# A change to a kernel

A Trainium2 kernel in Tile for eight cores. Each change is traced through the code before it is run; then its result is given, and at the end why.

## The inputs

From the reference program:

~~~python
kernel_name = 'mk_xattn_seq_d1_seqx_r4_669047'
~~~

The reference program's inputs, by name, type and shape, before any split over the cores:

~~~text
x: bfloat16 [32, 256, 320]
ctx_2048: bfloat16 [32, 120, 512]
fside_S_0: bfloat16 [256]
L0_xattn_W_q: bfloat16 [320, 320]
L0_xattn_W_k: bfloat16 [512, 320]
L0_xattn_W_v: bfloat16 [512, 320]
L0_xattn_W_k_ip: bfloat16 [512, 320]
L0_xattn_W_v_ip: bfloat16 [512, 320]
L0_xattn_W_out: bfloat16 [320, 320]
L0_xattn_b_out: bfloat16 [320]
~~~

## The kernel

This version passes the check below.

~~~python
import numpy as np
import concourse.bass as bass
from concourse import mybir
from concourse.kernels.custom_comms.operand import get_peer_info
from concourse.libnrt import PhysicalAddress, logical_to_physical_core_id
AF = mybir.ActivationFunctionType
ALU = mybir.AluOpType
AX = mybir.AxisListType
BF = mybir.dt.bfloat16
F32 = mybir.dt.float32
NB, S, C, T, TX, E, H = 4, 256, 320, 120, 116, 512, 20
def input_shard_spec():
    c = ("core_a", "core_b", "hbm")
    return {"x": (c, None, None), "ctx_2048": (c, None, None)}
def _const_tables():
    p = np.arange(128)
    tab = np.zeros((128, 34), np.float32)
    for hl in range(8):
        tab[:, hl * 4 : 4 + hl * 4] = (p // 16 == hl)[:, None]
    tab[:, 32] = (p % 32) < 16
    tab[:, 33] = (p % 32) >= 16
    return tab
def kernel(tc, ins, outs):
    nc = tc.nc
    x, ctx, fs = ins["x"], ins["ctx_2048"], ins["fside_S_0"]
    wq, wk, wv = ins["L0_xattn_W_q"], ins["L0_xattn_W_k"], ins["L0_xattn_W_v"]
    wki, wvi = ins["L0_xattn_W_k_ip"], ins["L0_xattn_W_v_ip"]
    wo, bo = ins["L0_xattn_W_out"], ins["L0_xattn_b_out"]
    out = outs[0]
    tab_d = nc.inline_tensor(_const_tables(), name="tab")
    ET = mybir.EngineType
    LO, HI = float(2.0**-60), float(2.0**60)
    LAST = NB - 1
    with (
        tc.sbuf_pool(name="const", bufs=1) as cp,
        tc.sbuf_pool(name="pp", bufs=10) as ppool,
        tc.sbuf_pool(name="small", bufs=2) as sm,
        tc.psum_pool(name="psS", bufs=2) as psS,
        tc.psum_pool(name="psU", bufs=2) as psU,
        tc.psum_pool(name="psW", bufs=2) as psW,
    ):
        tab = cp.tile([128, 34], F32, name="tabs")
        hm = tab[:, 0:32]
        idn = cp.tile([128, 128], BF, name="idn")
        ones = cp.tile([128, 128], BF, name="ones")
        xs = cp.tile([128, 8, 384], BF, name="xs")
        ctxs = cp.tile([128, NB, E], BF, name="ctxs")
        Wq = cp.tile([128, 3, 384], BF, name="Wq")
        Wk = cp.tile([128, 4, 384], BF, name="Wk")
        Wv = cp.tile([128, 4, C], BF, name="Wv")
        Wki = cp.tile([128, 4, 384], BF, name="Wki")
        Wvi = cp.tile([128, 4, 384], BF, name="Wvi")
        Wo = cp.tile([128, 3, C], BF, name="Wo")
        Wpc = cp.tile([128, NB, C], BF, name="Wpc")
        bob = cp.tile([128, C], BF, name="bob")
        msk = cp.tile([128, 2], BF, name="msk")
        mh = cp.tile([128, 1], F32, name="mh")
        msk32 = cp.tile([128, 2], F32, name="msk32")
        xT = cp.tile([128, NB, 3, S], BF, name="xT")
        qT = cp.tile([128, NB, 3, S], BF, name="qT")
        ctxT = cp.tile([128, NB, 4, T], BF, name="ctxT")
        kE = cp.tile([128, NB, 3, TX], BF, name="kE")
        kO = cp.tile([128, NB, 3, TX], BF, name="kO")
        G = cp.tile([128, NB, T], BF, name="G")
        V = cp.tile([128, NB, H, 21], BF, name="V")
        rnip = cp.tile([128, 16], F32, name="rnip")
        ipx = cp.tile([16, E], BF, name="ipx")
        ipT = cp.tile([128, 4, 16], BF, name="ipT")
        kipb = cp.tile([128, 3, NB, 32], BF, name="kipb")
        vipb = cp.tile([128, 3, NB, 80], BF, name="vipb")
        aip = cp.tile([128, NB, 2, 80], F32, name="aip")
        comb = [cp.tile([128, 2, 512], BF, name=f"comb{i}") for i in range(2)]
        res = cp.tile([128, 8, C], BF, name="res")
        gath = cp.tile([128, NB, 7, 2 * C], BF, name="gath")
        rmx = cp.tile([128, 2, 2, H], F32, name="rmx")
        rmn = cp.tile([128, 2, 2, H], F32, name="rmn")
        good = cp.tile([128, 4 * H], BF, name="good")
        goodb = cp.tile([128, 4 * H], BF, name="goodb")
        flag = cp.tile([1, 1], F32, name="flag")
        flags = cp.tile([1, 8], F32, name="flags")
        fsum = cp.tile([1, 1], F32, name="fsum")
        fint = cp.tile([1, 1], mybir.dt.int32, name="fint")
        xsf = xs[:].rearrange("p q c -> p (q c)")[:, 0 : 8 * C]
        res2 = xsf.rearrange("p (q c) -> p q c", c=C)
        gath2 = cp.tile([128, 7, 8 * C], BF, name="gath2")
        def kview(w):
            return w[:, :].rearrange("(k p) c -> p k c", p=128)
        def load_x(b, eng):
            eng.dma_start(
                out=xs[:, 2 * b : 2 * b + 2, 0:C],
                in_=x[b].rearrange("(st p) c -> p st c", p=128),
            )
        nc.scalar.dma_start(out=ctxs[0:T, 0, :], in_=ctx[0])
        load_x(0, nc.sync)
        nc.scalar.dma_start(out=Wk[:, :, 0:C], in_=kview(wk))
        nc.sync.dma_start(out=Wq[:, 0:2, 0:C], in_=kview(wq[0:256, :]))
        nc.sync.dma_start(out=Wq[0:64, 2, 0:C], in_=wq[256:320, :])
        nc.sync.dma_start(out=tab[:], in_=tab_d[:, :])
        nc.scalar.preload_act_table_set("natural_log_exp_and_others")
        warm = cp.tile([128, 512], BF, name="warm")
        nc.vector.memset(warm[:], 0.0)
        nc.gpsimd.memset(idn[:], 0.0)
        nc.gpsimd.affine_select(
            out=idn[:],
            in_=idn[:],
            compare_op=ALU.not_equal,
            fill=1.0,
            base=0,
            pattern=[[-1, 128]],
            channel_multiplier=1,
        )
        nc.vector.memset(xs[:, 0:2, C:384], 0.0)
        nc.vector.memset(Wk[:, :, C:384], 0.0)
        nc.gpsimd.memset(Wq[:, :, C:384], 0.0)
        nc.gpsimd.memset(Wq[64:128, 2, :], 0.0)
        nc.gpsimd.memset(xs[:, 2:8, C:384], 0.0)
        nc.sync.dma_start(out=ctxs[0:T, 1, :], in_=ctx[1])
        load_x(1, nc.sync)
        for b in range(NB):
            nc.sync.dma_start(out=ipx[4 * b : 4 * b + 4, :], in_=ctx[b, TX:T, :])
        nc.sync.dma_start(out=Wki[:, :, 0:C], in_=kview(wki))
        nc.sync.dma_start(out=Wvi[:, :, 0:C], in_=kview(wvi))
        nc.sync.dma_start(out=Wv[:], in_=kview(wv))
        nc.sync.dma_start(out=Wo[:, 0:2, :], in_=kview(wo[0:256, :]))
        nc.sync.dma_start(out=Wo[0:64, 2, :], in_=wo[256:320, :])
        nc.sync.dma_start(out=msk[:], in_=fs[:].rearrange("(st p) -> p st", p=128))
        for b in range(NB):
            nc.sync.dma_start(out=Wpc[80:81, b, :], in_=bo[:].unsqueeze(0))
        for b in (2, 3):
            nc.sync.dma_start(out=ctxs[0:T, b, :], in_=ctx[b])
            load_x(b, nc.sync)
        nc.gpsimd.memset(ones[:], 1.0)
        nc.gpsimd.memset(mh[:], -0.5)
        nc.gpsimd.memset(Wki[:, :, C:384], 0.0)
        nc.gpsimd.memset(Wvi[:, :, C:384], 0.0)
        nc.gpsimd.memset(rmx[:], 1.0)
        nc.gpsimd.memset(rmn[:], 1.0)
        nc.gpsimd.memset(vipb[:], 0.0)
        nc.gpsimd.memset(V[:, :, :, 16:17], 1.0)
        for cb in comb:
            nc.gpsimd.memset(cb[:, :, 320:384], 0.0)
            nc.gpsimd.memset(cb[:, :, 465:512], 0.0)
            nc.gpsimd.memset(cb[:, :, 464:465], 1.0)
        nc.gpsimd.tensor_copy(msk32[:], msk[:])
        def wtile(shape, dt, name):
            return psW.tile(shape, dt, name=name, tag="W")
        def utile(shape, dt, name):
            return psU.tile(shape, dt, name=name, tag="U")
        def prep_ctxT(b):
            ct = wtile([128, 4, 128], BF, "ct")
            for k in range(4):
                nc.tensor.transpose(
                    ct[:, k, 0:T], ctxs[0:T, b, k * 128 : (k + 1) * 128], idn[0:T, 0:T]
                )
            yield
            nc.scalar.copy(ctxT[:, b, :, :], ct[:, :, 0:T])
        def prep_xT(b):
            xt = wtile([128, 3, S], BF, "xt")
            for k in range(3):
                for st in range(2):
                    nc.tensor.transpose(
                        xt[:, k, st * 128 : (st + 1) * 128],
                        xs[:, 2 * b + st, k * 128 : (k + 1) * 128],
                        idn[:],
                    )
            yield
            nc.vector.tensor_copy(xT[:, b, :, :], xt[:])
        def prep_q(b, js, eng="act"):
            qp = wtile([128, 2, S], F32, "qp")
            for i, j in enumerate(js):
                for k in range(3):
                    nc.tensor.matmul(
                        qp[:, i, :],
                        lhsT=Wq[:, k, j * 128 : (j + 1) * 128],
                        rhs=xT[:, b, k, :],
                        start=k == 0,
                        stop=k == 2,
                    )
            yield
            dst = qT[:, b, js[0] : js[-1] + 1, :]
            if eng == "act":
                nc.scalar.mul(dst, qp[:, 0 : len(js), :], 0.25)
            else:
                nc.vector.tensor_scalar(dst, qp[:, 0 : len(js), :], 0.25, None, op0=ALU.mult)
        def prep_kG(b, js=(0, 1, 2), withG=True, split=False):
            kp = wtile([128, 4, 128], F32, "kp")
            n = len(js)
            for i, j in enumerate(js):
                for k in range(4):
                    nc.tensor.matmul(
                        kp[:, i, 0:T],
                        lhsT=Wk[:, k, j * 128 : (j + 1) * 128],
                        rhs=ctxT[:, b, k, :],
                        start=k == 0,
                        stop=k == 3,
                    )
            if withG:
                for k in range(4):
                    nc.tensor.matmul(
                        kp[0:T, 3, 0:T],
                        lhsT=ctxT[:, b, k, :],
                        rhs=ctxT[:, b, k, :],
                        start=k == 0,
                        stop=k == 3,
                    )
            yield
            sj = slice(js[0], js[-1] + 1)
            nc.scalar.mul(kE[:, b, sj, :], kp[:, 0:n, 0:TX], tab[:, 32:33])
            if split:
                nc.vector.tensor_scalar(
                    kO[:, b, sj, :], kp[:, 0:n, 0:TX], tab[:, 33:34], None, op0=ALU.mult
                )
            else:
                nc.scalar.mul(kO[:, b, sj, :], kp[:, 0:n, 0:TX], tab[:, 33:34])
            if withG:
                nc.scalar.copy(G[0:TX, b, :], kp[0:TX, 3, 0:T])
        def prep_vc(b):
            nc.gpsimd.tensor_tensor(
                V[0:TX, b, :, 17:21],
                G[0:TX, b, TX:T].unsqueeze(1).to_broadcast([TX, H, 4]),
                rnip[0:TX, 4 * b : 4 * b + 4].unsqueeze(1).to_broadcast([TX, H, 4]),
                op=ALU.mult,
            )
            yield
        def prep_v(b):
            vp = wtile([128, 512], F32, "vp")
            for k in range(4):
                nc.tensor.matmul(
                    vp[0:TX, 0:C],
                    lhsT=ctxT[:, b, k, 0:TX],
                    rhs=Wv[:, k, :],
                    start=k == 0,
                    stop=k == 3,
                )
            yield
            nc.scalar.copy(
                V[0:TX, b, :, 0:16], vp[0:TX, 0:C].rearrange("p (h d) -> p h d", d=16)
            )
        def prep_rnip():
            junk = sm.tile([16, E], BF, name="junk", bufs=1)
            n2 = sm.tile([16, 1], F32, name="n2", bufs=1)
            nc.scalar.activation(junk[:], ipx[:], AF.Square, accum_out=n2[:])
            rn = sm.tile([16, 1], F32, name="rn", bufs=1)
            nc.vector.tensor_scalar(n2[:], n2[:], 1e-24, None, op0=ALU.max)
            nc.gpsimd.tensor_tensor(rn[:], n2[:], mh[0:16], op=ALU.pow)
            dg = sm.tile([16, 16], F32, name="dg", bufs=1)
            nc.vector.tensor_scalar(
                dg[:], idn[0:16, 0:16], rn[:, 0:1], 0.5, op0=ALU.mult, op1=ALU.mult
            )
            on32 = sm.tile([16, 128], F32, name="on32", bufs=1)
            nc.gpsimd.memset(on32[:], 1.0)
            yield
            rp = wtile([128, 512], F32, "rp")
            nc.tensor.matmul(rp[:, 0:16], lhsT=on32[:], rhs=dg[:], start=True, stop=True)
            yield
            nc.vector.tensor_copy(rnip[:], rp[:, 0:16])
        def prep_ipT():
            it = wtile([128, 4, 16], BF, "it")
            for k in range(4):
                nc.tensor.transpose(
                    it[:, k, :], ipx[:, k * 128 : (k + 1) * 128], idn[0:16, 0:16]
                )
            yield
            nc.vector.tensor_copy(ipT[:], it[:])
        def prep_ip(which):
            W = (Wki, Wvi)[which]
            ip = wtile([128, 512], F32, "ip")
            for j in range(3):
                for k in range(4):
                    nc.tensor.matmul(
                        ip[:, j * 16 : (j + 1) * 16],
                        lhsT=W[:, k, j * 128 : (j + 1) * 128],
                        rhs=ipT[:, k, :],
                        start=k == 0,
                        stop=k == 3,
                    )
            yield
            for j in range(3):
                nh = 8 if j < 2 else 4
                dst = (
                    kipb[:, j, :, 0 : 4 * nh]
                    if which == 0
                    else vipb[:, j, :, 32 * j : 32 * j + 4 * nh]
                )
                nc.vector.tensor_tensor(
                    dst.rearrange("p b (h n) -> p b h n", n=4),
                    ip[:, j * 16 : (j + 1) * 16]
                    .rearrange("p (b n) -> p b n", n=4)
                    .unsqueeze(2)
                    .to_broadcast([128, NB, nh, 4]),
                    hm[:, 0 : 4 * nh]
                    .rearrange("p (h n) -> p h n", n=4)
                    .unsqueeze(1)
                    .to_broadcast([128, NB, nh, 4]),
                    op=ALU.mult,
                )
        def prep_wa(b):
            wp = wtile([128, 512], F32, "wp")
            for j in range(3):
                kk = 128 if j < 2 else 64
                nc.tensor.matmul(
                    wp[0:80, 0:C],
                    lhsT=vipb[0:kk, j, b, :],
                    rhs=Wo[0:kk, j, :],
                    start=j == 0,
                    stop=j == 2,
                )
            for st in range(2):
                for j in range(3):
                    n = 32 if j < 2 else 16
                    o = C + st * 80 + j * 32
                    nc.tensor.matmul(
                        wp[:, o : o + n],
                        lhsT=qT[:, b, j, st * 128 : (st + 1) * 128],
                        rhs=kipb[:, j, b, 0:n],
                        start=True,
                        stop=True,
                    )
            yield
            nc.scalar.copy(Wpc[0:80, b, :], wp[0:80, 0:C])
            nc.scalar.copy(
                aip[:, b, :, :], wp[:, C : C + 160].rearrange("p (s f) -> p s f", s=2)
            )
        def heat(n, mk=None):
            hp = (mk or utile)([128, 512], F32, "hp")
            for _ in range(n):
                nc.tensor.matmul(
                    hp[:], lhsT=warm[:, 0:128], rhs=warm[:], start=True, stop=True
                )
        Pa, Wa, Pt, St, Sp = {}, {}, {}, {}, {}
        def unit_heads(b, u):
            if b < LAST or u == 2:
                u = 4 if b == LAST else u
                return [
                    (4 * u + h, st, (slice(None), h, slice(st * 128, st * 128 + 128)))
                    for h in range(4)
                    for st in range(2)
                ]
            st, r0 = u // 3, 2 * ((u % 3) % 2)
            return [
                (2 * (4 * jj + r0 + i) + pr, st, (slice(None), 2 * i + jj, slice(pr * 128, pr * 128 + 128)))
                for i in range(2)
                for jj in range(2)
                for pr in range(2)
            ]
        def unit_S(b, u):
            sp = psS.tile([128, 2, 2, S], F32, name="sp", tag="S")
            if b < LAST or u == 2:
                uu = 4 if b == LAST else u
                for pr in range(2):
                    for i in range(2):
                        slot = 2 * uu + i
                        j, rg = slot // 4, 32 * (slot % 4)
                        nc.tensor.matmul(
                            sp[0:TX, i, pr, :],
                            lhsT=(kE, kO)[pr][rg : rg + 32, b, j, :],
                            rhs=qT[rg : rg + 32, b, j, :],
                            start=True,
                            stop=True,
                        )
            else:
                st, r0 = u // 3, 2 * ((u % 3) % 2)
                for jj in range(2):
                    for pr in range(2):
                        for i in range(2):
                            rg = 32 * (r0 + i)
                            nc.tensor.matmul(
                                sp[0:TX, i, jj, pr * 128 : pr * 128 + 128],
                                lhsT=(kE, kO)[pr][rg : rg + 32, b, jj, :],
                                rhs=qT[rg : rg + 32, b, jj, st * 128 : st * 128 + 128],
                                start=True,
                                stop=True,
                            )
            Sp[b, u] = sp
        def unit_exp(b, u):
            P = ppool.tile([128, 4, S], BF, name="P")
            po = P[0:TX]
            if b < LAST or u == 2:
                po = po.rearrange("p (i r) s -> p i r s", r=2)
            else:
                po = po.rearrange("p (i r) s -> p i r s", i=2)
            nc.scalar.activation(po, Sp[b, u][0:TX], AF.Exp)
            Pt[b, u] = P
            for h, st, ix in unit_heads(b, u):
                Pa[b, h, st] = P[(slice(0, TX),) + ix[1:]]
        def unit_U(b, u, heads=None):
            P = Pt[b, u]
            W = ppool.tile([128, 4, S], BF, name="W", bufs=9)
            for i in range(2):
                up = psU.tile([128, 2, S], F32, name="up", tag="U")
                nc.tensor.matmul(
                    up[0:TX],
                    lhsT=G[0:TX, b, 0:TX],
                    rhs=P[0:TX, 2 * i : 2 * i + 2, :],
                    start=True,
                    stop=True,
                )
                nc.vector.tensor_tensor(
                    W[0:TX, 2 * i : 2 * i + 2, :],
                    up[0:TX],
                    P[0:TX, 2 * i : 2 * i + 2, :],
                    op=ALU.mult,
                )
            for h, st, ix in heads or unit_heads(b, u):
                Wa[b, h, st] = W[(slice(0, TX),) + ix[1:]]
        def new_stats(b):
            for nm, sh in (("lu", [128, 2, 2, H]), ("rq", [128, 2, H]),
                           ("g", [128, 2, H, 4]), ("gm", [128, 2, H]), ("es", [128, 2, H])):
                St[b, nm] = sm.tile(sh, F32, name=nm)
        def pv_mm(b, pv, st, hs, off=0):
            for h in hs:
                o = h * 22 + off
                nc.tensor.matmul(
                    pv[:, o : o + 21],
                    lhsT=Pa[b, h, st],
                    rhs=V[0:TX, b, h, :],
                    start=True,
                    stop=True,
                )
                nc.tensor.matmul(
                    pv[:, o + 21 : o + 22],
                    lhsT=Wa[b, h, st],
                    rhs=ones[0:TX, 0:1],
                    start=True,
                    stop=True,
                )
        def norms(b, pvv, ss, pool, later=False):
            lu, rq = St[b, "lu"], St[b, "rq"]
            rl, qm = lu[:, 0, ss, :], lu[:, 1, ss, :]
            rq = rq[:, ss, :]
            nc.vector.tensor_scalar(qm, pvv[:, :, :, 21], 1e-38, None, op0=ALU.max)
            if pool:
                nc.gpsimd.tensor_tensor(
                    rq, qm, mh[:].unsqueeze(2).to_broadcast([128, ss.stop - ss.start, H]), op=ALU.pow
                )
            else:
                nc.scalar.activation(rq, qm, AF.Ln)
                nc.scalar.activation(rq, rq, AF.Exp, scale=-0.5)
            nc.vector.reciprocal(rl, pvv[:, :, :, 16])
            def fin():
                nc.vector.scalar_tensor_tensor(
                    rq, in0=rl, scalar=1e12, in1=rq, op0=ALU.mult, op1=ALU.min
                )
            if later:
                return fin
            fin()
        def fin_pv(b, st):
            if st == 0:
                new_stats(b)
                St[b, "pvs"] = sm.tile([128, 2, 440], F32, name="pvs")
            pv = wtile([128, 512], F32, "pv")
            pv_mm(b, pv, st, range(H))
            yield
            nc.scalar.copy(St[b, "pvs"][:, st, :], pv[:, 0:440])
        def fin_pvc(b, h0, h1, sts=(0, 1)):
            if h0 == 0:
                new_stats(b)
                St[b, "pvs"] = sm.tile([128, 2, 440], F32, name="pvs")
            nh = h1 - h0
            pv = wtile([128, 512], F32, "pv")
            for i, st in enumerate(sts):
                pv_mm(b, pv, st, range(h0, h1), (i * nh - h0) * 22)
            yield
            ss = slice(sts[0], sts[-1] + 1)
            nc.scalar.copy(
                St[b, "pvs"][:, ss, h0 * 22 : h1 * 22],
                pv[:, 0 : len(sts) * nh * 22].rearrange("p (s f) -> p s f", s=len(sts)),
            )
        def fin_st1(b, pool=False):
            norms(b, St[b, "pvs"][:].rearrange("p s (h e) -> p s h e", e=22), slice(0, 2), pool)
            if b != LAST - 1:
                check_acc(b)
            yield
        def fin_st2(b, eng):
            lu, rq, g = (St[b, nm] for nm in ("lu", "rq", "g"))
            pvv = St[b, "pvs"][:].rearrange("p s (h e) -> p s h e", e=22)
            eng.tensor_tensor(
                g[:], pvv[:, :, :, 17:21], rq[:].unsqueeze(3).to_broadcast([128, 2, H, 4]), op=ALU.mult
            )
            gf = g[:].rearrange("p s h n -> p s (h n)")
            eng.tensor_tensor(gf, gf, aip[:, b, :, :], op=ALU.add)
            rl = lu[:, 0]
            if b == LAST - 1:
                yield
                rl2 = sm.tile([128, 2, H], F32, name="rl2", bufs=1)
                nc.scalar.copy(rl2[:], rl)
                rl = rl2
            for st in range(2):
                nc.gpsimd.tensor_tensor(
                    comb[b % 2][:, st, 0:C].rearrange("p (h d) -> p h d", d=16),
                    pvv[:, st, :, 0:16],
                    rl[:, st, :].unsqueeze(2).to_broadcast([128, H, 16]),
                    op=ALU.mult,
                )
            yield
        def fin_ch1b(b, eng):
            g, gm = St[b, "g"], St[b, "gm"]
            nc.vector.tensor_reduce(gm[:], g[:], axis=AX.X, op=ALU.max)
            eng.tensor_tensor(
                g[:], g[:], gm[:].unsqueeze(3).to_broadcast([128, 2, H, 4]), op=ALU.subtract
            )
            yield
        def check_acc(b):
            lu = St[b, "lu"]
            nc.vector.tensor_tensor(rmx[:], rmx[:], lu[:], op=ALU.max)
            nc.vector.tensor_tensor(rmn[:], rmn[:], lu[:], op=ALU.min)
        def fin_ch1(b, eng, ss=slice(0, 2)):
            g, gm = St[b, "g"][:, ss], St[b, "gm"][:, ss]
            gf = g.rearrange("p s h n -> p s (h n)")
            eng.tensor_tensor(gf, gf, aip[:, b, ss, :], op=ALU.add)
            yield
            nc.vector.tensor_reduce(gm, g, axis=AX.X, op=ALU.max)
            eng.tensor_tensor(
                g, g, gm.unsqueeze(3).to_broadcast([128, ss.stop - ss.start, H, 4]), op=ALU.subtract
            )
        def fin_ch2(b, eng, ss=slice(0, 2), mid=None):
            n = ss.stop - ss.start
            g, es = St[b, "g"][:, ss], St[b, "es"][:, ss]
            nc.scalar.activation(g, g, AF.Exp)
            nc.vector.tensor_reduce(es, g, axis=AX.X, op=ALU.add)
            nc.vector.reciprocal(es, es)
            if mid:
                mid()
            if eng is nc.vector and n == 1:
                nc.vector.scalar_tensor_tensor(
                    comb[b % 2][:, ss, 384:464].rearrange("p s (h n) -> p s h n", n=4),
                    in0=es.unsqueeze(3).to_broadcast([128, n, H, 4]),
                    scalar=msk32[:, ss],
                    in1=g,
                    op0=ALU.mult,
                    op1=ALU.mult,
                )
                return
            eng.tensor_tensor(
                es, es, msk[:, ss].unsqueeze(2).to_broadcast([128, n, H]), op=ALU.mult
            )
            eng.tensor_tensor(
                comb[b % 2][:, ss, 384:464].rearrange("p s (h n) -> p s h n", n=4),
                g,
                es.unsqueeze(3).to_broadcast([128, n, H, 4]),
                op=ALU.mult,
            )
            yield
        def fin_tp(b, act=False):
            cb = comb[b % 2]
            tp = wtile([128, 2, 4, 128], BF, "tp")
            for st in range(2):
                for k in range(3):
                    nc.tensor.transpose(
                        tp[:, st, k, :], cb[:, st, k * 128 : (k + 1) * 128], idn[:]
                    )
                nc.tensor.transpose(tp[:, st, 3, :], cb[:, st, 384:512], idn[:])
            yield
            ts = sm.tile([128, 2, 4, 128], BF, name="ts")
            (nc.scalar.copy if act else nc.vector.tensor_copy)(ts[:], tp[:])
            St[b, "tsA"] = ts[:, :, 0:3, :]
            St[b, "tsB"] = ts[:, :, 3, :]
        def fin_tph(b, st, act=False, mk=None, hot=0):
            cb = comb[b % 2]
            tp = (mk or wtile)([128, 4, 128], BF, "tph")
            for k in range(4):
                for _ in range(hot if k == 3 else 0):
                    nc.tensor.transpose(tp[:, 3, :], idn[:], idn[:])
                nc.tensor.transpose(tp[:, k, :], cb[:, st, k * 128 : (k + 1) * 128], idn[:])
            yield
            ts = sm.tile([128, 4, 128], BF, name="tsh")
            (nc.scalar.copy if act else nc.vector.tensor_copy)(ts[:], tp[:])
            St[b, "ts", st] = ts
        def fin_tpA(b, sts=(0, 1), act=False, mk=None):
            cb = comb[b % 2]
            tp = (mk or wtile)([128, 2, 3, 128], BF, "tpA")
            for st in sts:
                for k in range(3):
                    nc.tensor.transpose(
                        tp[:, st, k, :], cb[:, st, k * 128 : (k + 1) * 128], idn[:]
                    )
            yield
            if (b, "tsA") not in St or len(sts) == 2:
                St[b, "tsA"] = sm.tile([128, 2, 3, 128], BF, name="tsA", bufs=1)
            ts = St[b, "tsA"]
            ss = slice(sts[0], sts[-1] + 1)
            (nc.scalar.copy if act else nc.vector.tensor_copy)(ts[:, ss], tp[:, ss])
        def fin_tpB(b, sts=(0, 1), act=False, mk=None):
            cb = comb[b % 2]
            tp = (mk or wtile)([128, 2, 128], BF, "tpB")
            for st in sts:
                nc.tensor.transpose(tp[0:81, st, :], cb[:, st, 384:465], idn[:])
            yield
            if (b, "tsB") not in St or len(sts) == 2:
                St[b, "tsB"] = sm.tile([128, 2, 128], BF, name="tsB", bufs=1)
            ts = St[b, "tsB"]
            ss = slice(sts[0], sts[-1] + 1)
            (nc.scalar.copy if act else nc.vector.tensor_copy)(ts[0:81, ss], tp[0:81, ss])
        def fp_res(b, st, fp):
            for k in range(3):
                n = min(128, C - k * 128)
                nc.tensor.matmul(
                    fp[:, k * 128 : k * 128 + n],
                    lhsT=xT[:, b, k, st * 128 : (st + 1) * 128],
                    rhs=idn[:, 0:n],
                    start=k == 0,
                    stop=False,
                )
        def fp_text(b, st, fp, first=False):
            for k in range(3):
                kk = 128 if k < 2 else 64
                nc.tensor.matmul(
                    fp[:, 0:C],
                    lhsT=(
                        St[b, "ts", st][0:kk, k, :]
                        if (b, "ts", st) in St
                        else St[b, "tsA"][0:kk, st, k, :]
                    ),
                    rhs=Wo[0:kk, k, :],
                    start=first and k == 0,
                    stop=False,
                )
        def fp_ip(b, st, fp):
            nc.tensor.matmul(
                fp[:, 0:C],
                lhsT=(
                    St[b, "ts", st][0:81, 3, :]
                    if (b, "ts", st) in St
                    else St[b, "tsB"][0:81, st, :]
                ),
                rhs=Wpc[0:81, b, :],
                start=False,
                stop=True,
            )
        def fin_fp(b, st):
            fp = wtile([128, 512], F32, "fp")
            pool = b == 0
            if not pool:
                fp_res(b, st, fp)
            fp_text(b, st, fp, pool)
            fp_ip(b, st, fp)
            yield
            if pool:
                fpc = sm.tile([128, C], F32, name="fpc", bufs=1)
                nc.scalar.copy(fpc[:], fp[:, 0:C])
                nc.gpsimd.tensor_tensor(
                    res[:, 2 * b + st, :], fpc[:], xs[:, 2 * b + st, 0:C], op=ALU.add
                )
            else:
                nc.scalar.copy(res[:, 2 * b + st, :], fp[:, 0:C])
        def fin_fpx(b, st):
            fp = wtile([128, 512], F32, "fp")
            fp_res(b, st, fp)
            fp_text(b, st, fp)
            fp_ip(b, st, fp)
            yield
            nc.scalar.copy(res2[:, 2 * b + st, :], fp[:, 0:C])
        groups = [list(range(8))]
        def phys_of(arm, r):
            lg = arm.logical - arm.logical % 8 + r
            ph = logical_to_physical_core_id(lg, arm.node_id_4, trn_type="TRN2")
            return PhysicalAddress.from_phys(ph, node_id=arm.node_id_4)
        def exchange(cc, sem, slots, mine, store, first=None):
            for arm in tc.SwitchCoreId([ET.Pool, ET.SP], n=128):
                rank = arm.logical % 8
                root = phys_of(arm, 0)
                if rank == 0:
                    total = 0
                    for r in range(1, 8):
                        src = phys_of(arm, r)
                        total += bin(get_peer_info(src, root).peer_dma_mask).count("1")
                    if first:
                        first()
                    cc.wait_entry_barrier(synchronizes=[slots])
                    cc.wait_inc(sem, total, acquire=[slots])
                    store()
                else:
                    peer = get_peer_info(arm.pa, root)
                    cc.remote_dma(
                        slots[:, rank - 1, :],
                        mine,
                        remote_sem=sem,
                        pid=peer.peer_pid,
                        routing_id=peer.peer_routing_id,
                        dma_engine_mask=peer.peer_dma_mask,
                    )
        def send(cc, b, sts=(0, 1), sem=None):
            ss = slice(sts[0], sts[-1] + 1)
            cs = slice(sts[0] * C, (sts[-1] + 1) * C)
            mine = res[:, 2 * b + sts[0] : 2 * b + sts[-1] + 1, :]
            ob = out.rearrange("(r b) (st p) c -> b p r st c", b=NB, p=128)[b]
            def own():
                nc.sync.dma_start(out=ob[:, 0, ss], in_=mine)
            if b == LAST:
                nc.scalar.dma_start(out=ob[:, 0, ss], in_=mine)
            def store():
                if len(sts) == 1:
                    nc.sync.dma_start(out=ob[:, 1:8, sts[0], :], in_=gath[:, b, :, cs])
                else:
                    for r in range(1, 8):
                        nc.sync.dma_start(
                            out=ob[:, r, ss],
                            in_=gath[:, b, r - 1, cs].rearrange("p (st c) -> p st c", c=C),
                        )
            exchange(
                cc,
                cc.sems[b] if sem is None else cc.sems[sem],
                gath[:, b, :, cs],
                mine.rearrange("p s c -> p (s c)"),
                store,
                own if b < LAST else None,
            )
            yield
        def check_good():
            nc.vector.tensor_scalar(
                goodb[:], rmx[:].rearrange("p a s h -> p (a s h)"), HI, None, op0=ALU.is_le
            )
            nc.vector.scalar_tensor_tensor(
                good[:],
                in0=rmn[:].rearrange("p a s h -> p (a s h)"),
                scalar=LO,
                in1=goodb[:],
                op0=ALU.is_ge,
                op1=ALU.mult,
            )
        def check_mm():
            cq = wtile([128, 512], F32, "cq")
            nc.tensor.matmul(
                cq[0:1, 0 : 4 * H], lhsT=ones[:, 0:1], rhs=good[:], start=True, stop=True
            )
            St["cq"] = cq
        def check_send(cc):
            cq = St["cq"]
            nc.vector.tensor_reduce(flag[:], cq[0:1, 0 : 4 * H], axis=AX.X, op=ALU.add)
            cc.remote_dma_broadcast_einops(
                flags[:], flag[:], remote_sem=cc.sems[NB], repeat="R p f -> S p (R f)"
            )
        def check_recv(cc):
            cc.wait_inc(cc.sems[NB], 16, acquire=[flags[:]])
            nc.vector.tensor_reduce(fsum[:], flags[:], axis=AX.X, op=ALU.add)
            nc.vector.tensor_copy(fint[:], fsum[:])
        def run(t):
            for _ in t:
                pass
        def exact_P(b, u):
            P = ppool.tile([128, 4, S], BF, name="P")
            for st in range(2):
                sl = slice(st * 128, (st + 1) * 128)
                sp = psS.tile([128, 2, 512], F32, name="spx", tag="S")
                for i in range(2):
                    slot = 2 * u + i
                    j, rg = slot // 4, 32 * (slot % 4)
                    for pr in range(2):
                        nc.tensor.matmul(
                            sp[:, i, pr * TX : (pr + 1) * TX],
                            lhsT=qT[rg : rg + 32, b, j, sl],
                            rhs=(kE, kO)[pr][rg : rg + 32, b, j, :],
                            start=True,
                            stop=True,
                        )
                spv = sp[:, :, 0 : 2 * TX].rearrange("p i (r t) -> p i r t", t=TX)
                nm = sm.tile([128, 2, 2], F32, name="nm")
                nc.vector.tensor_reduce(nm[:], spv, axis=AX.X, op=ALU.max)
                nc.vector.tensor_scalar(nm[:], nm[:], -1.0, None, op0=ALU.mult)
                Px = sm.tile([128, 4, TX], BF, name="Px")
                for i in range(2):
                    for r in range(2):
                        nc.scalar.activation(
                            Px[:, 2 * i + r, :], spv[:, i, r, :], AF.Exp, bias=nm[:, i, r : r + 1]
                        )
                pt = wtile([128, 4, 128], BF, "pt")
                for h in range(4):
                    nc.tensor.transpose(pt[0:TX, h, :], Px[:, h, :], idn[:])
                nc.vector.tensor_copy(P[0:TX, :, sl], pt[0:TX])
            Pt[b, u] = P
            heads = [
                (4 * u + h, st, (slice(None), h, slice(st * 128, st * 128 + 128)))
                for h in range(4)
                for st in range(2)
            ]
            for h, st, ix in heads:
                Pa[b, h, st] = P[(slice(0, TX),) + ix[1:]]
            unit_U(b, u, heads)
        def exact_path(cc):
            for b in range(1, NB):
                for st in range(2):
                    St.pop((b, "ts", st), None)
            for b in range(NB):
                for u in range(5):
                    exact_P(b, u)
                for t in (
                    fin_pv(b, 0),
                    fin_pv(b, 1),
                    fin_st1(b, True),
                    fin_st2(b, nc.gpsimd),
                    fin_ch1b(b, nc.gpsimd),
                    fin_ch2(b, nc.gpsimd),
                    fin_tpA(b),
                    fin_tpB(b),
                    fin_fpx(b, 0),
                    fin_fpx(b, 1),
                ):
                    run(t)
            def store():
                ob = out.rearrange("(r b) (st p) c -> p r (b st) c", b=NB, p=128)
                nc.sync.dma_start(out=ob[:, 0], in_=res2)
                for r in range(1, 8):
                    nc.sync.dma_start(
                        out=ob[:, r],
                        in_=gath2[:, r - 1, :].rearrange("p (q c) -> p q c", c=C),
                    )
            exchange(
                cc,
                cc.sems[NB + 1],
                gath2[:],
                xsf,
                store,
            )
        ev, held = {}, []
        def add(t, *slots):
            for n, ph in slots:
                ev.setdefault((n, ph), []).append(t)
        def warmup(n):
            while len(held) >= 2:
                run(held.pop(0))
            heat(n, wtile)
        hot = {}
        def phase(n, ph):
            for t in ev.get((n, ph), []):
                if ph == "C":
                    if n in hot:
                        warmup(hot[n])
                    while len(held) >= 2:
                        run(held.pop(0))
                    held.append(t)
                next(t, None)
                if ph != "C" and t in held and t.gi_frame is None:
                    held.remove(t)
        def pe(t, n, *more):
            add(t, (n, "C"), (n + 1, "A"), *more)
        add(prep_rnip(), (1, "B"), (3, "C"), (4, "A"))
        pe(prep_v(0), 1)
        pe(prep_ipT(), 1)
        add(prep_vc(0), (4, "B"))
        for b in range(1, NB):
            n0 = 5 * (b - 1)
            pe(prep_ctxT(b), max(n0 - 1, 0))
            pe(prep_xT(b), n0)
            pe(prep_kG(b), n0 + 1)
            pe(prep_q(b, (0, 1)), n0 + 2)
            if b == 1:
                pe(prep_ip(0), 2)
                pe(prep_ip(1), 3)
            add(prep_vc(b), (n0 + 6, "B"))
            pe(prep_v(b), n0 + (4 if b == LAST else 3))
            pe(prep_q(b, (2,)), n0 + (3 if b == LAST else 4))
        for b, n in enumerate((4, 7, 11, 15)):
            pe(prep_wa(b), n)
        with tc.collective(
            replica_groups=groups, shared_outs=[gath[:], gath2[:], flags[:]], sems=NB + 5
        ) as cc:
            d0 = [None]
            def d0_steps():
                d0[0] = ops(s0, vw(St[LAST, "pvs"][:, 0, :]), nc.gpsimd, nc.vector)
                for names in ("qm rl", "ln rs mn g add cv max sub", "exp", "sum rec pip"):
                    d0[0](names)
                    yield
            def acc2():
                check_acc(LAST - 1)
                yield
            last = 5 * NB - 1
            for b, (p0, p1, q1, q2, q3, q4, q5, tp, f0, f1) in enumerate(
                (
                    (5, 6, (7, "B"), (8, "A"), (9, "B"), (9, "B"), (10, "B"), 12, 14, 15),
                    (8, 10, (11, "B"), (12, "A"), (13, "B"), (13, "B"), (14, "B"), 16, 17, 17),
                    (13, 15, (16, "B"), (16, "B"), (17, "B"), (18, "A"), None, 18, 19, 19),
                )
            ):
                fast = b == LAST - 1
                eng = nc.gpsimd
                pe(fin_pvc(b, 0, 10), p0)
                pe(fin_pvc(b, 10, 20), p1)
                add(fin_st1(b), q1)
                st2 = fin_st2(b, eng)
                add(st2, q2)
                if fast:
                    add(st2, q3)
                add(fin_ch1b(b, nc.vector if fast else eng), q3)
                add(fin_ch2(b, nc.gpsimd), q4 if fast else q5)
                if fast:
                    d0s = d0_steps()
                    add(pv30, (18, "A"))
                    add(d0s, (18, "A"))
                    add(acc2(), (18, "A"))
                if fast:
                    add(fp11, (18, "A"))
                    pe(fin_tph(b, 0, True, hot=5), tp)
                    pe(fin_tph(b, 1, True), tp)
                    pe(fin_fp(b, 0), f0)
                else:
                    if b == 1:
                        pe(fin_tph(b, 0, True), tp)
                        pe(fin_tph(b, 1), tp)
                    else:
                        pe(fin_tp(b), tp)
                    pe(fin_fp(b, 0), f0)
                    if b == 1:
                        pv30 = fin_pvc(LAST, 0, 20, (0,))
                        add(pv30, (17, "C"))
                    if b == 1:
                        fp11 = fin_fp(b, 1)
                        add(fp11, (f1, "C"))
                    else:
                        pe(fin_fp(b, 1), f1)
                    if b == 1:
                        add(send(cc, b, (0,)), (f1 + 1, "A"))
                        add(send(cc, b, (1,), NB + 4), (f1 + 1, "B"))
                    else:
                        add(send(cc, b), (f1 + 1, "B"))
            add(d0s, (last - 1, "B"), (last, "A"), (last, "B"))
            with tc.manual_schedule(engines={ET.PE, ET.Activation, ET.DVE}):
                U = [(n // 5, n % 5) for n in range(5 * NB)]
                heat(7)
                run(prep_ctxT(0))
                run(prep_xT(0))
                heat(1)
                run(prep_kG(0, (0,), True, True))
                run(prep_q(0, (0,), "dve"))
                heat(1)
                unit_S(*U[0])
                unit_S(*U[1])
                unit_exp(*U[0])
                run(prep_kG(0, (1, 2), False))
                run(prep_q(0, (1, 2), "dve"))
                s0, s1 = slice(0, 1), slice(1, 2)
                def uh(u, st):
                    return [h for h, t, _ in unit_heads(LAST, u) if t == st]
                def vw(pv):
                    return pv[:, 0:440].rearrange("p (s h e) -> p s h e", s=1, e=22)
                def bc(t, n):
                    return t.unsqueeze(3).to_broadcast([128, 1, H, n])
                def cbv(ss):
                    return comb[LAST % 2][:, ss, 0:C].rearrange("p s (h d) -> p s h d", d=16)
                def ops(ss, pvv, ve, ge):
                    st = ss.start
                    sd = St[LAST, "lu"], St[LAST, "rq"][:, ss, :], St[LAST, "g"][:, ss]
                    lu, rq, g = sd
                    rl, qm = lu[:, 0, ss, :], lu[:, 1, ss, :]
                    gm, es = St[LAST, "gm"][:, ss], St[LAST, "es"][:, ss]
                    gf = g.rearrange("p s h n -> p s (h n)")
                    o = {}
                    o["qm"] = lambda: nc.vector.tensor_scalar(
                        qm, pvv[:, :, :, 21], 1e-38, None, op0=ALU.max
                    )
                    o["ln"] = lambda: nc.scalar.activation(rq, qm, AF.Ln)
                    o["rs"] = lambda: nc.scalar.activation(rq, rq, AF.Exp, scale=-0.5)
                    o["rl"] = lambda: nc.vector.reciprocal(rl, pvv[:, :, :, 16])
                    o["mn"] = lambda: nc.vector.scalar_tensor_tensor(
                        rq, in0=rl, scalar=1e12, in1=rq, op0=ALU.mult, op1=ALU.min
                    )
                    o["cv"] = lambda: ve.tensor_tensor(
                        cbv(ss), pvv[:, :, :, 0:16], bc(rl, 16), op=ALU.mult
                    )
                    o["g"] = lambda: ge.tensor_tensor(g, pvv[:, :, :, 17:21], bc(rq, 4), op=ALU.mult)
                    o["add"] = lambda: ge.tensor_tensor(gf, gf, aip[:, LAST, ss, :], op=ALU.add)
                    o["max"] = lambda: nc.vector.tensor_reduce(gm, g, axis=AX.X, op=ALU.max)
                    o["sub"] = lambda: nc.vector.tensor_tensor(g, g, bc(gm, 4), op=ALU.subtract)
                    o["exp"] = lambda: nc.scalar.activation(g, g, AF.Exp)
                    o["sum"] = lambda: nc.vector.tensor_reduce(es, g, axis=AX.X, op=ALU.add)
                    o["rec"] = lambda: nc.vector.reciprocal(es, es)
                    o["pip"] = lambda: nc.vector.scalar_tensor_tensor(
                        comb[LAST % 2][:, ss, 384:464].rearrange("p s (h n) -> p s h n", n=4),
                        in0=bc(es, 4),
                        scalar=msk32[:, st : st + 1],
                        in1=g,
                        op0=ALU.mult,
                        op1=ALU.mult,
                    )
                    def go(names):
                        for nm in names.split():
                            o[nm]()
                    return go
                pv31 = None
                for n in range(5 * NB):
                    phase(n, "A")
                    if n + 1 < 5 * NB:
                        unit_exp(*U[n + 1])
                    unit_U(*U[n])
                    if n + 2 < 5 * NB:
                        unit_S(*U[n + 2])
                    phase(n, "B")
                    phase(n, "C")
                    if n == 5 * NB - 1:
                        pv31 = psS.tile([128, 2, 512], F32, name="pv31", tag="S")
                        for u in (2, 3):
                            pv_mm(LAST, pv31[:, 0, :], 1, uh(u, 1))
                d1 = ops(s1, vw(pv31[:, 0, :]), nc.vector, nc.vector)
                phase(5 * NB, "A")
                run(send(cc, LAST - 1, (0,)))
                pv_mm(LAST, pv31[:, 0, :], 1, uh(4, 1))
                fp31 = psS.tile([128, 2, 512], F32, name="fp31", tag="S")
                t0 = fin_tph(LAST, 0, True, utile)
                next(t0)
                fp21 = fin_fp(LAST - 1, 1)
                next(fp21)
                fp30 = wtile([128, 512], F32, "fp30")
                fp_res(LAST, 0, fp30)
                fp_res(LAST, 1, fp31[:, 0, :])
                d1("qm ln rs rl cv mn g add")
                run(t0)
                tA1 = fin_tpA(LAST, (1,), True, utile)
                next(tA1)
                run(fp21)
                run(send(cc, LAST - 1, (1,), NB + 3))
                run(tA1)
                fp_text(LAST, 0, fp30)
                fp_ip(LAST, 0, fp30)
                d1("max sub exp")
                nc.scalar.copy(res[:, 2 * LAST, :], fp30[:, 0:C])
                run(send(cc, LAST, (0,)))
                fp_text(LAST, 1, fp31[:, 0, :])
                check_acc(LAST)
                d1("sum rec pip")
                check_good()
                tB1 = fin_tpB(LAST, (1,), False, utile)
                next(tB1)
                check_mm()
                run(tB1)
                check_send(cc)
                fp_ip(LAST, 1, fp31[:, 0, :])
                nc.scalar.copy(res[:, 2 * LAST + 1, :], fp31[:, 0, 0:C])
                run(send(cc, LAST, (1,), NB + 2))
            check_recv(cc)
            v = nc.values_load(fint[0:1, 0:1])
            with tc.If(v < 8 * 128 * 4 * H):
                exact_path(cc)
~~~

## The check

Each version is built for the chip and then run in the instruction-level simulator with its race detector on. The run must end, and the outputs must be finite and agree with the reference within bounds. A version can fail by a data race, a semaphore race, a deadlock, NaN or inf, wrong values, a read of memory that it has not written, or a refusal by the build. The simulator fills memory that was never written with NaN and refuses most reads of bytes that still belong to an earlier tile. Tile gives a tile its slot at its first write; tiles of one tag take their slots in the order in which the code first writes them, while other ready work may be reordered; a deadlock over slots is found when the kernel is built.

## Change 1, to the kernel above

~~~diff
--- before.py
+++ after.py
@@ -480,11 +480,6 @@
             gf = g[:].rearrange("p s h n -> p s (h n)")
             eng.tensor_tensor(gf, gf, aip[:, b, :, :], op=ALU.add)
             rl = lu[:, 0]
-            if b == LAST - 1:
-                yield
-                rl2 = sm.tile([128, 2, H], F32, name="rl2", bufs=1)
-                nc.scalar.copy(rl2[:], rl)
-                rl = rl2
             for st in range(2):
                 nc.gpsimd.tensor_tensor(
                     comb[b % 2][:, st, 0:C].rearrange("p (h d) -> p h d", d=16),
@@ -878,8 +873,6 @@
                 add(fin_st1(b), q1)
                 st2 = fin_st2(b, eng)
                 add(st2, q2)
-                if fast:
-                    add(st2, q3)
                 add(fin_ch1b(b, nc.vector if fast else eng), q3)
                 add(fin_ch2(b, nc.gpsimd), q4 if fast else q5)
                 if fast:
@@ -889,6 +882,7 @@
                     add(acc2(), (18, "A"))
                 if fast:
                     add(fp11, (18, "A"))
+                    add(send(cc, 1, (1,), NB + 4), (18, "A"))
                     pe(fin_tph(b, 0, True, hot=5), tp)
                     pe(fin_tph(b, 1, True), tp)
                     pe(fin_fp(b, 0), f0)
@@ -909,11 +903,10 @@
                         pe(fin_fp(b, 1), f1)
                     if b == 1:
                         add(send(cc, b, (0,)), (f1 + 1, "A"))
-                        add(send(cc, b, (1,), NB + 4), (f1 + 1, "B"))
                     else:
                         add(send(cc, b), (f1 + 1, "B"))
             add(d0s, (last - 1, "B"), (last, "A"), (last, "B"))
-            with tc.manual_schedule(engines={ET.PE, ET.Activation, ET.DVE}):
+            with tc.manual_schedule(engines={ET.PE, ET.Activation, ET.DVE, ET.Pool}):
                 U = [(n // 5, n % 5) for n in range(5 * NB)]
                 heat(7)
                 run(prep_ctxT(0))
~~~

### Trace

1. The hunks in order.
 - `fin_st2` loses the `b == LAST - 1` yield, tile `rl2` and its ScalarE copy; Pool's `comb` multiply reads `lu[:, 0]` directly.
 - `add(st2, q3)` is dropped, so `st2` for b=2 has only slot (16,"B").
 - `add(send(cc, 1, (1,), NB + 4), (18, "A"))` is added after `fp11`.
 - The same send leaves (18,"B").
 - `ET.Pool` joins the manually scheduled engines. No pool tag grows; `rl2` goes.

2. Does the shortened `st2` still do everything? At (16,"B") one `next` runs `g`, `gf`, both `comb` multiplies and reaches the final `yield`. Nothing follows that yield. In that slot, b=0's `send(cc, 0)` is listed first, then `fin_st1(2)`, then `st2`. `norms` therefore writes `rl` and `rq` before `st2` reads them. `pvs` for b=2 gets its second half from `fin_pvc(2, 10, 20)`, started at (15,"C") and ended by (16,"A"). `aip` for b=2 comes from `prep_wa(2)` at 11. All inputs are written first.

3. Did `rl2` protect `rl` from an overwrite? `lu[2]` is written by `norms` only; `acc2` reads it at (18,"A"). With bufs=2, the next user of its slot would be a fourth-later tile in the exact path, not `lu[3]`, which takes the slot of `lu[1]`. `lu[1]`'s Pool read is at (12,"A"). The removed copy carried data convenience and a ScalarE-to-Pool wait; Tile derives the DVE-to-Pool wait from `reciprocal` directly. GpSimd's operands are all SBUF, so its lack of a PSUM port is not touched.

4. Writing `comb[0]` at (16,"B") instead of (17,"B"): is an older reader alive? Its b=0 readers are the transposes of `fin_tp(0)` at (12,"C"). b=1 uses `comb[1]`, transposed at (16,"C"). b=2's transposes come at (18,"C"), after `fin_ch2(2)` at (18,"A"). Clear.

5. The moved send: is `res[:, 3, :]` written before it is traced? At (17,"C"), `fin_fp(1,0)` is held, then `pv30`; entering `fp11`, two are held, so `fin_fp(1,0)` is run out. At (18,"A") the order is: `fin_fp(1,0)` (exhausted), `send(cc, 1, (0,))`, `fin_ch2(2)`, `pv30`, `d0s`, `acc2`, `fp11`, the moved send. `nc.scalar.copy(res[:, 2 * b + st, :], ...)` of `fp11` thus precedes it, and the dependency is tracked. The generator is created once and listed once, so semaphore index 8 of `NB + 5 = 9` is used by one exchange. Its slots are `gath[:, 1, :, 320:640]`, disjoint from the first half's 0:320. No increment is shared.

6. Pool in written order: can a Pool instruction wait on something written later? In this kernel such a cycle needs a slot whose release sits later in the text. Pool first-writes `g` for b=0,1,2, plus one-time `rn`, `on32` and `res`. `g[2]` at (16,"B") needs `g[0]`, last used by `fin_ch2(0)` at (10,"B"). In the other direction, tiles Pool reads: `pvs[2]` written at (14,"A") needs `pvs[0]`, read at (8,"A"); `pvs[3]` at (18,"A") needs `pvs[1]`, read at (12,"A"). `g[3]` at (18,"B") needs `fin_ch2(1)` at (14,"B"). `es[3]` at (19,"B") needs the same. `fpc`, bufs=1: the second copy follows the first Pool add in the text. Every edge points backwards.

7. Early Pool work: `prep_vc(0)` at (4,"B") needs `rnip`, copied at (4,"A"), and `G` from the first `prep_kG`. `prep_vc(1)` at 11 likewise follows `prep_kG(1)` at 1. Backwards again.

8. Does the in-order Pool create a cycle between cores? Rank 0 blocks in `cc.wait_inc(sem, total, ...)` before `st2(2)` and later `fin_ch2(2)`. The peers' `cc.remote_dma` needs their own `res`, and possibly the entry barrier, whose wait stands ahead of `cc.wait_inc` in rank 0's arm. Sends occur in one order on all cores: 0, 1a, 1b, 2a, 2b, 3a, the flag broadcast, 3b. Peer sends need no later work of rank 0. The cost is stall time. How the builder places `SwitchCoreId` arms in a manual Pool order is not printed.

9. Weighing: no fault was found. The riskiest point is Pool's order around the blocking exchanges, closed by the peers' sends depending on their own `mine`; the moved read of `res` is closed by `add(fp11, (18, "A"))` ahead of it. The forecast is a pass.

Verdict before the run: it passes the check (chance of passing: 80 in 100).

### Result

The version passed the check.

## Why change 1 passed

A near version read memory that it had not written, or went out of bounds:

~~~text
concourse.bass_interp.WorkerFailure: Worker process crashed during simulation: 2 (exit code 1)
Worker 2 raised RuntimeError: Attempt to read data for sbuf tensor res_143 (id: 36) accessed memory that's uninitialized
~~~

From that version to this one:

~~~diff
--- before.py
+++ after.py
@@ -877,5 +877,4 @@
                 add(fin_ch2(b, nc.gpsimd), q4 if fast else q5)
                 if fast:
-                    add(send(cc, 1, (1,), NB + 4), (18, "A"))
                     d0s = d0_steps()
                     add(pv30, (18, "A"))
@@ -884,4 +883,5 @@
                 if fast:
                     add(fp11, (18, "A"))
+                    add(send(cc, 1, (1,), NB + 4), (18, "A"))
                     pe(fin_tph(b, 0, True, hot=5), tp)
                     pe(fin_tph(b, 1, True), tp)
~~~

The place most easily broken is the second half-send of batch 1, `res[:, 3, :]`. Those bytes are written only by `nc.scalar.copy(res[:, 2 * b + st, :], fp[:, 0:C])` when `fp11` is resumed. `phase` resumes the generators of a slot in the order they were added, and Tile takes its dependencies from the order in which the code issues accesses. At (18,"A") this version adds `fp11` and then `send(cc, 1, (1,), NB + 4)`, so the send reads `res` after the copy, with a tracked dependency.

The near version adds the same send in that slot ahead of `d0s = d0_steps()`, hence ahead of `add(fp11, (18, "A"))`. The send is then issued first and no earlier write of that `res` slice exists to depend on. Its message, `sbuf tensor res_143 ... uninitialized`, on worker 2, fits a sending peer reading its source; the message does not name the instruction, but these lines are all that differ. The rule comes from the code and the message.

The new Pool order also holds: `cc.wait_inc` only declares a coming count and holds no engine by default, so that call does not block rank 0's later Pool instructions; what `cc.wait_entry_barrier` does on Pool is not printed.

On a chip. No chip run of this version is shown, and a pass in the simulator leaves that open.

The trace in hindsight. Step 5 decided it: `fp11`'s copy precedes the moved send in slot (18,"A").

Step 8 is false: "Rank 0 blocks in `cc.wait_inc(sem, total, ...)`" and "The cost is stall time". By default that call executes nothing; later accesses of the acquired `gath` slice, here the store DMAs, wait.

Step 3 is false in "a fourth-later tile in the exact path": with bufs=2, `lu[2]`'s slot passes to the second-later `lu`, the exact path's b=0 one, after `lu[3]`.

Step 2 is false in "`send(cc, 0)` is listed first": `prep_vc(3)`, added at (`n0 + 6`, "B") with `n0` = 10, stands before it in (16,"B"). It is harmless, since the order of that send, `fin_st1(2)` and `st2` is as stated.

Step 7 is false in two places. `prep_vc(1)` runs at (6,"B"), with 11 being the slot of `prep_vc(2)`. `rnip` is copied at (3,"C"), where entering `prep_v(1)` with two generators held runs `prep_rnip` out. Both still precede their readers or follow their sources, so the conclusion stands.

Step 9's "blocking exchanges" repeats step 8. The pass settles the doubt about `SwitchCoreId` arms in Pool order for the simulator; step 8 rested on that unprinted placement.

To carry over. When a send is moved between slots of a hand-ordered schedule, check that within the new slot it is added after the generator that writes its source bytes.
